# A change to a kernel

A Trainium2 kernel in raw Bass. Each change is traced through the code before it is run; then its result is given, and at the end why.

## The inputs

From the reference program:

~~~python
kernel_name = 'mk_dlrm_tower_d1_rec_r8_b8f143'
~~~

The reference program's inputs, by name, type and shape:

~~~text
dense_ctx: float32 [2048, 16]
ids: int32 [2048, 39]
tbl_0: float32 [1000, 32]
tbl_1: float32 [125000, 32]
tbl_2: float32 [12500, 32]
tbl_3: float32 [12500, 32]
tbl_4: float32 [1000, 32]
tbl_5: float32 [1250, 32]
tbl_6: float32 [1000, 32]
tbl_7: float32 [1000, 32]
tbl_8: float32 [12500, 32]
tbl_9: float32 [1000, 32]
tbl_10: float32 [1000, 32]
tbl_11: float32 [1000, 32]
tbl_12: float32 [1250, 32]
tbl_13: float32 [125000, 32]
tbl_14: float32 [1000, 32]
tbl_15: float32 [1000, 32]
tbl_16: float32 [125000, 32]
tbl_17: float32 [1250, 32]
tbl_18: float32 [125000, 32]
tbl_19: float32 [1250, 32]
tbl_20: float32 [1250, 32]
tbl_21: float32 [125000, 32]
tbl_22: float32 [125000, 32]
tbl_23: float32 [12500, 32]
tbl_24: float32 [1000, 32]
tbl_25: float32 [12500, 32]
tbl_26: float32 [1000, 32]
tbl_27: float32 [125000, 32]
tbl_28: float32 [1250, 32]
tbl_29: float32 [1000, 32]
tbl_30: float32 [1000, 32]
tbl_31: float32 [1000, 32]
tbl_32: float32 [1250, 32]
tbl_33: float32 [1000, 32]
tbl_34: float32 [1250, 32]
tbl_35: float32 [1250, 32]
tbl_36: float32 [1250, 32]
tbl_37: float32 [1000, 32]
tbl_38: float32 [12500, 32]
W_top1: float32 [757, 512]
b_top1: float32 [512]
W_top2: float32 [512, 256]
b_top2: float32 [256]
W_top3: float32 [256, 1]
L0_rec_w: float32 [32, 741, 32]
~~~

## The kernel

This version passes the check below.

~~~python
import numpy as np
import concourse.bass as bass
from concourse import mybir
from contextlib import ExitStack
P = 128
F = 39
D = 32
B = 2048
NB = 512
NT = B // NB
TPG = NB // P
C = P // D
NG = -(-F // C)
DENSE = 16
H1, H2 = 512, 256
PAIRS = F * (F - 1) // 2
def fields_in(g):
    return min(C, F - C * g)
def plan():
    units, steps, first_step = [], [], []
    for g in range(NG):
        first_step.append(len(steps))
        start = len(units)
        for gi in range(g + 1):
            js = range(C * g, C * g + fields_in(g))
            for j in js if gi < g else reversed(js):
                if C * gi < j:
                    units.append((g, gi, j))
        for u in range(start, len(units), 2):
            steps.append(list(range(u, min(u + 2, len(units)))))
    first_step.append(len(steps))
    return units, steps, first_step
UNITS, STEPS, FIRST_STEP = plan()
NU, NS = len(UNITS), len(STEPS)
STEP_OF = {u: n for n, us in enumerate(STEPS) for u in us}
UPT = P // C
NZ = -(-(PAIRS + DENSE) // P)
def place_sums():
    free = [(t, v % 4, C * (v // 4)) for t in range(NZ) for v in range(UPT)
            if not (t == NZ - 1 and v % 4 == 0 and C * (v // 4) < DENSE)]
    places, behind_two, behind_three = [], None, None
    for g, gi, j in UNITS:
        n = min(C, j - C * gi)
        if n == 1 and behind_three:
            place, behind_three = behind_three, None
        elif n == 2 and behind_two and behind_two[0] == free[0][0]:
            place, behind_two = behind_two, None
        else:
            place = free.pop(0)
            tile, quad, row = place
            if n == 2:
                behind_two = (tile, quad, row + 2)
            if n == 3 or (n == 2 and fields_in(g) < C):
                behind_three = (tile, quad, row + 3)
                behind_two = behind_two if n == 3 else None
        places.append(place)
    return places
PLACES = place_sums()
WP = 8
NP = NU // WP
SELW = 2 * D - 1
R = 5
assert NU % WP == 0 and NG % R == 0 and NG % 2 == 0
LEAD = 9
SPLIT_LAG = 0
def bring(steps_ahead, chunks_ahead):
    places = {}
    for g in range(2, NG):
        places.setdefault(max(FIRST_STEP[max(g - chunks_ahead, 1)], FIRST_STEP[g] - steps_ahead), []).append(g)
    return places
BRING_FIRST = bring(8, 1)
BRING = bring(LEAD, 2)
def at(t, per_group, n):
    return per_group * t + n
MLP = ([(1, m, k) for m in range(H1 // P) for k in range(NZ)]
       + [(2, m, k) for m in range(H2 // P) for k in range(H1 // P)]
       + [(3, 0, k) for k in range(H2 // P)])
LAYER_INPUTS = {1: NZ, 2: H1 // P, 3: H2 // P}
ITEM = {(1, m): m for m in range(H1 // P)} | {(2, m): H1 // P + m for m in range(H2 // P)} | {(3, 0): H1 // P + H2 // P}
NI = len(ITEM)
def mlp_pieces(batch):
    done = batch * 3 // 2
    return MLP[done:(batch + 1) * 3 // 2]
def last_step_with(gi):
    return max(STEP_OF[u] for u in range(NU) if UNITS[u][1] == gi)
def last_step_of_tile(tile):
    return max(STEP_OF[u] for u in range(NU) if PLACES[u][0] == tile)
def pieces_for(g):
    def needed(x):
        return -(-(STEPS[FIRST_STEP[x + 1] - 1][-1] + 1) // WP) if x >= 0 else 0
    return range(needed(g - 1), needed(g))
def tower(nc, tables, ids, dense, w, w1, b1, w2, b2, w3, sel_in, ident_in, y):
    F32, F32R, I32 = mybir.dt.float32, mybir.dt.float32r, mybir.dt.int32
    ALU, ACT = mybir.AluOpType, mybir.ActivationFunctionType
    IDX_A = 5 * C
    with ExitStack() as ctx:
        def sb(name, shape, dt=F32):
            return ctx.enter_context(nc.sbuf_tensor(name, shape, dt))
        def sem(name):
            return ctx.enter_context(nc.semaphore(name))
        w4 = sb("w4", [P, NU, P], F32R)
        e_rows = sb("e_rows", [P, R, TPG, P])
        eT = sb("eT", [P, NG, NB])
        parts = sb("parts", [P, 2, 2, NB], F32R)
        e4 = sb("e4", [P, 2, C, NB], F32R)
        prod = sb("prod", [P, 4, 2, NB])
        zT = sb("zT", [P, NZ, NB])
        h1 = sb("h1", [P, H1 // P, NB])
        w1s = sb("w1s", [P, NZ, H1])
        w2s = sb("w2s", [P, H1 // P, H2])
        w3s = sb("w3s", [P, H2 // P])
        b1s = sb("b1s", [P, H1 // P])
        b2s = sb("b2s", [P, H2 // P])
        sel = sb("sel", [P, SELW])
        ident = sb("ident", [P, P])
        dense_g = sb("dense_g", [P, TPG, DENSE])
        idx_a = sb("idx_a", [P, IDX_A * TPG], I32)
        idx_b = sb("idx_b", [P, (F - IDX_A) * TPG], I32)
        stage = h1[:, :, :].rearrange("p m n -> p (m n)").rearrange("p (s n) -> p s n", s=2)
        h2 = zT[:, NZ - H2 // P:NZ, :]
        y_sb = h1[0:1, 0, :]
        scratch = nc.dram_tensor("scratch", (2, C, 2, D, NB), F32, kind="Internal").ap()
        u_ps = ctx.enter_context(nc.psum_tensor("u_ps", [P, 2, 2, NB], F32))
        z_ps = ctx.enter_context(nc.psum_tensor("z_ps", [P, 2, NB], F32))
        t_ps = ctx.enter_context(nc.psum_tensor("t_ps", [P, NB], F32))
        m_ps = ctx.enter_context(nc.psum_tensor("m_ps", [P, NB], F32))
        s_const = sem("s_const")
        s_mlpw = sem("s_mlpw")
        s_idxa = sem("s_idxa")
        s_idxb = sem("s_idxb")
        s_dense = sem("s_dense")
        s_rows = [sem(f"s_rows{r}") for r in range(R)]
        s_tp = sem("s_tp")
        s_eh = sem("s_eh")
        s_et = sem("s_et")
        s_el = sem("s_el")
        s_scr = sem("s_scr")
        s_e4 = [sem("s_e40"), sem("s_e41")]
        s_stage = [sem("s_stage0"), sem("s_stage1")]
        s_wh = sem("s_wh")
        s_wl = sem("s_wl")
        s_held = sem("s_held")
        s_pad = sem("s_pad")
        s_u = sem("s_u")
        s_mul = sem("s_mul")
        s_red = sem("s_red")
        s_z = sem("s_z")
        s_zc = sem("s_zc")
        s_m = sem("s_m")
        s_mc = sem("s_mc")
        s_y = sem("s_y")
        ROWS = 16 * TPG
        E4 = 16 * 2
        E4_GROUP = E4 * NG // 2
        def rows_count(g):
            return ROWS * sum(fields_in(x) for x in range(g % R, g + 1, R))
        def rows_group(g):
            return rows_count(NG - R + g % R)
        def e4_count(g):
            return E4 * (g // 2 + 1)
        def hold(eng):
            eng.sem_inc(s_held, 1)
        block = ctx.enter_context(nc.Block())
        @block.gpsimd
        def _(pool):
            def group(t, first):
                for g in range(NG):
                    if g == 0:
                        pool.wait_ge(s_idxa, at(t, 16, 16))
                        hold(pool)
                    if C * g == IDX_A:
                        pool.wait_ge(s_idxb, at(t, 16, 16))
                        hold(pool)
                    if not first or g >= R:
                        pool.wait_ge(s_tp, at(t, NG, g - R + 1))
                        hold(pool)
                    for q in range(fields_in(g)):
                        f = C * g + q
                        idx, col = (idx_a, f * TPG) if f < IDX_A else (idx_b, (f - IDX_A) * TPG)
                        for n in range(TPG):
                            pool.indirect_dma_start(
                                e_rows[:, g % R, n, D * q:D * q + D], None, tables[f],
                                bass.IndirectOffsetOnAxis(ap=idx[:, col + n:col + n + 1], axis=0),
                            ).then_inc(s_rows[g % R], 16)
            group(0, True)
            with pool.Fori(1, NT) as t:
                group(t, False)
        @block.sync
        def _(sp):
            def load_piece(k):
                if k >= NP:
                    return
                if k >= 2:
                    sp.wait_ge(s_wl, k - 1)
                for r in range(4):
                    sp.dma_start(stage[D * r:D * r + D, k % 2, :],
                                 w[:, k * WP * P:(k + 1) * WP * P]).then_inc(s_stage[k % 2], 16)
            def stack_chunk(t, g, first):
                nj = fields_in(g)
                here = scratch[g % 2, 0:nj]
                if not first or g >= 2:
                    sp.wait_ge(s_e4[g % 2], at(t, E4_GROUP, e4_count(g) - E4))
                    hold(sp)
                sp.wait_ge(s_eh, at(t, NG, g + 1))
                hold(sp)
                sp.dma_start(here[:, 0], parts[0:D * nj, g % 2, 0, :].bitcast(F32)).then_inc(s_scr, 16)
                sp.wait_ge(s_el, at(t, NG, g + 1))
                hold(sp)
                sp.dma_start(here[:, 1], parts[0:D * nj, g % 2, 1, :].bitcast(F32)).then_inc(s_scr, 16)
                if not first or g >= 2:
                    sp.wait_ge(s_u, at(t, NS, FIRST_STEP[g - 1] if g >= 2 else FIRST_STEP[NG - 1 + g] - NS))
                    hold(sp)
                sp.wait_ge(s_scr, at(t, 32 * NG, 32 * (g + 1)))
                hold(sp)
                for r in range(2):
                    sp.dma_start(e4[2 * D * r:2 * D * (r + 1), g % 2, 0:nj, :].bitcast(F32),
                                 here.rearrange("j h a n -> (h a) j n")).then_inc(s_e4[g % 2], 16)
            def group(t, first):
                if not first:
                    sp.wait_ge(s_z, at(t, 1, 0))
                    hold(sp)
                    sp.wait_ge(s_tp, at(t, NG, 0))
                    hold(sp)
                dense_rows = dense[0:1] if first else dense[bass.ds(t, 1)]
                idx_rows = ids[0:1] if first else ids[bass.ds(t, 1)]
                next_rows = ids[1:2] if first else ids[bass.ds(t + 1, 1)]
                sp.dma_start(idx_b[:, :], idx_rows[:, :, IDX_A * TPG:].rearrange("t p n -> p (t n)")).then_inc(s_idxb, 16)
                sp.dma_start(dense_g[:, :, :], dense_rows.rearrange("t p n d -> p (t n) d")).then_inc(s_dense, 16)
                for g in range(NG):
                    if first:
                        for k in pieces_for(g):
                            load_piece(k + 2)
                    stack_chunk(t, g, first)
                    if C * (g + 1) == IDX_A:
                        sp.dma_start(idx_a[:, :], next_rows[:, :, 0:IDX_A * TPG].rearrange("t p n -> p (t n)")).then_inc(s_idxa, 16)
            sp.dma_start(idx_a[:, :], ids[0, :, 0:IDX_A * TPG]).then_inc(s_idxa, 16)
            sp.dma_start(ident[:, :], ident_in).then_inc(s_const, 16)
            load_piece(0)
            sp.dma_start(sel[:, :], sel_in).then_inc(s_const, 16)
            load_piece(1)
            group(0, True)
            with sp.Fori(1, NT) as t:
                group(t, False)
            sp.wait_ge(s_idxa, 16 * (NT + 1))
        @block.tensor
        def _(pe):
            def transpose_chunk(t, g, first):
                pe.wait_ge(s_rows[g % R], at(t, rows_group(g), rows_count(g)))
                if not first or g >= 1:
                    pe.wait_ge(s_et, at(t, NG, g))
                n = D * fields_in(g)
                for b in range(TPG):
                    last = nc.tensor.transpose(t_ps[0:n, b * P:b * P + P], e_rows[:, g % R, b, 0:n], ident[:, :])
                last.then_inc(s_tp, 1)
            def interact(t, n, first):
                g = UNITS[STEPS[n][0]][0]
                if n in FIRST_STEP:
                    pe.wait_ge(s_e4[g % 2], at(t, E4_GROUP, e4_count(g)))
                    if first:
                        pe.wait_ge(s_wl, max(pieces_for(g), default=0) + 1)
                if n >= 2:
                    pe.wait_ge(s_mul, at(t, NS, n - 1))
                for i, u in enumerate(STEPS[n]):
                    last = nc.tensor.matmul(u_ps[:, n % 2, i, :], w4[:, u, :], e4[:, g % 2, UNITS[u][2] - C * g, :],
                                            start=True, stop=True)
                last.then_inc(s_u, 1)
            def reduce(t, batch, first):
                pe.wait_ge(s_mul, at(t, NS, batch[-1] + 1))
                for n in batch:
                    for i, u in enumerate(STEPS[n]):
                        tile, quad, row = PLACES[u]
                        opens = (tile, quad) not in [x[:2] for x in PLACES[:u]]
                        closes = (tile, quad) not in [x[:2] for x in PLACES[u + 1:]] and (tile, quad) != (NZ - 1, 0)
                        if tile >= 2 and tile not in [x[0] for x in PLACES[:u]]:
                            pe.wait_ge(s_zc, at(t, NZ, tile - 1))
                        last = nc.tensor.matmul(z_ps[D * quad:D * quad + D, tile % 2, :],
                                                sel[:, D - 1 - row:2 * D - 1 - row], prod[:, n % 4, i, :],
                                                start=opens, stop=closes, skip_group_check=True)
                    last.then_inc(s_red, 1)
            def add_dense(t):
                pe.wait_ge(s_dense, at(t, 16, 16))
                for b in range(TPG):
                    last = nc.tensor.matmul(z_ps[0:DENSE, (NZ - 1) % 2, b * P:b * P + P], dense_g[:, b, :],
                                            ident[:, :], start=False, stop=b == TPG - 1, skip_group_check=True)
                last.then_inc(s_z, 1)
            def mlp_piece(t, layer, m, k):
                if (layer, m, k) == (1, 0, 0):
                    pe.wait_ge(s_mlpw, 16 * 5)
                    pe.wait_ge(s_zc, at(t, NZ, NZ))
                elif k == 0:
                    pe.wait_ge(s_mc, at(t, NI, ITEM[layer, m]))
                stop = k == LAYER_INPUTS[layer] - 1
                if layer == 1:
                    last = nc.tensor.matmul(m_ps[:, :], w1s[:, k, m * P:m * P + P], zT[:, k, :], start=k == 0, stop=stop)
                elif layer == 2:
                    last = nc.tensor.matmul(m_ps[:, :], w2s[:, k, m * P:m * P + P], h1[:, k, :], start=k == 0, stop=stop)
                else:
                    last = nc.tensor.matmul(m_ps[0:1, :], w3s[:, k:k + 1], h2[:, k, :], start=k == 0, stop=stop)
                if stop:
                    last.then_inc(s_m, 1)
            def group(t, first):
                transpose_chunk(t, 0, first)
                transpose_chunk(t, 1, first)
                for n in range(0, NS + 2, 2):
                    for x in range(n, min(n + 2, NS)):
                        for g in (BRING_FIRST if first else BRING).get(x, ()):
                            transpose_chunk(t, g, first)
                        interact(t, x, first)
                    if not first:
                        for piece in mlp_pieces(n // 2):
                            mlp_piece(t - 1, *piece)
                    if n >= 2:
                        reduce(t, range(n - 2, min(n, NS)), first)
                add_dense(t)
            pe.wait_ge(s_const, 32)
            group(0, True)
            with pe.Fori(1, NT) as t:
                group(t, False)
            for piece in MLP:
                mlp_piece(NT - 1, *piece)
        @block.scalar
        def _(act):
            def take_chunk(t, g, first):
                n = D * fields_in(g)
                if not first or g >= 2:
                    act.wait_ge(s_scr, at(t, 32 * NG, 32 * (g - 1)))
                act.wait_ge(s_tp, at(t, NG, g + 1))
                nc.scalar.copy(parts[0:n, g % 2, 0, :], t_ps[0:n, :]).then_inc(s_eh, 1)
                if not first:
                    act.wait_ge(s_mul, at(t, NS, last_step_with(g) + 1 - NS))
                nc.scalar.copy(eT[0:n, g, :], t_ps[0:n, :]).then_inc(s_et, 1)
            def weights_high(k):
                act.wait_ge(s_stage[k % 2], 64 * (k // 2 + 1))
                nc.scalar.copy(w4[:, k * WP:(k + 1) * WP, :].rearrange("p u n -> p (u n)"),
                               stage[:, k % 2, :]).then_inc(s_wh, 1)
            def take_z(t, tile, first):
                if tile < NZ - 1:
                    act.wait_ge(s_red, at(t, NS, last_step_of_tile(tile) + 1))
                else:
                    act.wait_ge(s_z, at(t, 1, 1))
                if not first and tile == 0:
                    act.wait_ge(s_m, at(t - 1, NI, H1 // P))
                nc.scalar.copy(zT[:, tile, :], z_ps[:, tile % 2, :]).then_inc(s_zc, 1)
            def take_mlp(t, layer, m, dst):
                act.wait_ge(s_m, at(t, NI, ITEM[layer, m] + 1))
                if layer == 1:
                    nc.scalar.activation(h1[:, m, :], m_ps[:, :], ACT.Relu, bias=b1s[:, m:m + 1]).then_inc(s_mc, 1)
                elif layer == 2:
                    nc.scalar.activation(h2[:, m, :], m_ps[:, :], ACT.Relu, bias=b2s[:, m:m + 1]).then_inc(s_mc, 1)
                else:
                    nc.scalar.copy(y_sb, m_ps[0:1, :]).then_inc(s_mc, 1)
                    act.wait_ge(s_mc, at(t, NI, NI))
                    act.sem_inc(s_held, 1)
                    act.dma_start(dst, y_sb).then_inc(s_y, 16)
            def group(t, first):
                if first:
                    for k in pieces_for(0):
                        weights_high(k)
                take_chunk(t, 0, first)
                if first:
                    for k in pieces_for(1):
                        weights_high(k)
                take_chunk(t, 1, first)
                for n in range(0, NS + 2, 2):
                    for x in (n, n + 1):
                        for g in (BRING_FIRST if first else BRING).get(x, ()):
                            if first:
                                for k in pieces_for(g):
                                    weights_high(k)
                            take_chunk(t, g, first)
                    if not first:
                        for layer, m, k in mlp_pieces(n // 2):
                            if k == LAYER_INPUTS[layer] - 1:
                                take_mlp(t - 1, layer, m, y[bass.ds(t - 1, 1), :])
                    for tile in range(NZ - 1):
                        if last_step_of_tile(tile) in (n - 2, n - 1):
                            take_z(t, tile, first)
                take_z(t, NZ - 1, first)
                if not first:
                    act.wait_ge(s_y, at(t, 16, 0))
            for dst, src in ((w1s[:, :, :], w1), (w2s[:, :, :], w2), (w3s[:, :], w3), (b1s[:, :], b1), (b2s[:, :], b2)):
                act.dma_start(dst, src).then_inc(s_mlpw, 16)
            group(0, True)
            act.wait_ge(s_mlpw, 16 * 5)
            with act.Fori(1, NT) as t:
                group(t, False)
            for layer, m in ITEM:
                take_mlp(NT - 1, layer, m, y[NT - 1:NT, :])
            act.wait_ge(s_y, 16 * NT)
        @block.vector
        def _(dve):
            def split_chunk(t, g, first):
                n = D * fields_in(g)
                dve.wait_ge(s_et, at(t, NG, g + 1))
                nc.vector.tensor_tensor(parts[0:n, g % 2, 1, :], eT[0:n, g, :], parts[0:n, g % 2, 0, :].bitcast(F32),
                                        ALU.subtract).then_inc(s_el, 1)
            def weights_low(k):
                dve.wait_ge(s_wh, k + 1)
                piece = w4[P // 2:P, k * WP:(k + 1) * WP, :].rearrange("p u n -> p (u n)")
                nc.vector.tensor_tensor(piece, stage[P // 2:P, k % 2, :], piece.bitcast(F32),
                                        ALU.subtract).then_inc(s_wl, 1)
            def multiply(t, n, first):
                dve.wait_ge(s_u, at(t, NS, n + 1))
                if n >= 4:
                    dve.wait_ge(s_red, at(t, NS, n - 3))
                elif n == 0 and not first:
                    dve.wait_ge(s_red, at(t, NS, 0))
                k = len(STEPS[n])
                gi = [UNITS[u][1] for u in STEPS[n]]
                e = eT[:, gi[0]:gi[-1] + 1, :]
                if k == 2 and gi[0] == gi[1]:
                    e = e.broadcast_to([P, 2, NB])
                nc.vector.tensor_tensor(prod[:, n % 4, 0:k, :], u_ps[:, n % 2, 0:k, :], e,
                                        ALU.mult).then_inc(s_mul, 1)
            def group(t, first):
                for g in (0, 1):
                    if first:
                        for k in pieces_for(g):
                            weights_low(k)
                    split_chunk(t, g, first)
                for n in range(NS):
                    for g in (BRING_FIRST if first else BRING).get(n - SPLIT_LAG, ()):
                        if first:
                            for k in pieces_for(g):
                                weights_low(k)
                        split_chunk(t, g, first)
                    multiply(t, n, first)
            nc.vector.memset(eT[D * fields_in(NG - 1):P, NG - 1, :], 0.0).then_inc(s_pad, 1)
            dve.wait_ge(s_pad, 1)
            group(0, True)
            with dve.Fori(1, NT) as t:
                group(t, False)
def kernel(**inputs):
    import numpy as _np
    import concourse.bacc as _bacc
    from concourse import mybir as _mybir
    from concourse.bass_utils import run_bass_kernel_spmd as _run
    nc = _bacc.Bacc("TRN2", target_bir_lowering=False, num_devices=1)
    arrays = {}
    def give(name, a):
        a = _np.ascontiguousarray(a)
        arrays[f"in_{name}_dram"] = a
        return nc.dram_tensor(f"in_{name}_dram", a.shape, _mybir.dt.from_np(a.dtype), kind="ExternalInput").ap()
    tables = [give(f"tbl_{f}", inputs[f"tbl_{f}"]) for f in range(F)]
    ids = _np.asarray(inputs["ids"])
    by_group = ids.reshape(NT, TPG, P, F).transpose(0, 2, 3, 1).reshape(NT, P, F * TPG)
    ids_in = give("ids", _np.concatenate([by_group, _np.zeros_like(by_group[:1])]))
    dense = _np.asarray(inputs["dense_ctx"]).reshape(NT, TPG, P, DENSE).transpose(0, 2, 1, 3)
    dense_in = give("dense", dense)
    w = _np.asarray(inputs["L0_rec_w"])
    w1 = _np.asarray(inputs["W_top1"])
    w_units = _np.zeros((D, NU, C, D), w.dtype)
    w1_rows = _np.zeros((NZ * P, H1), w1.dtype)
    for u, (g, gi, j) in enumerate(UNITS):
        tile, quad, row = PLACES[u]
        for q in range(min(C, j - C * gi)):
            i = C * gi + q
            pair = i * F - i * (i + 1) // 2 + j - i - 1
            w_units[:, u, q, :] = w[:, pair, :]
            w1_rows[tile * P + D * quad + row + q] = w1[pair]
    w1_rows[(NZ - 1) * P:(NZ - 1) * P + DENSE] = w1[PAIRS:]
    w_in = give("w", w_units.reshape(D, NU * P))
    w1_in = give("w1", w1_rows.reshape(NZ, P, H1).transpose(1, 0, 2))
    w2_in = give("w2", _np.asarray(inputs["W_top2"]).reshape(H1 // P, P, H2).transpose(1, 0, 2))
    w3_in = give("w3", _np.asarray(inputs["W_top3"]).reshape(H2 // P, P).T)
    b1_in = give("b1", _np.asarray(inputs["b_top1"]).reshape(H1 // P, P).T)
    b2_in = give("b2", _np.asarray(inputs["b_top2"]).reshape(H2 // P, P).T)
    sel = _np.zeros((P, SELW), _np.float32)
    for p in range(P):
        sel[p, D - 1 + p // D] = 1.0
    sel_in = give("sel", sel)
    ident_in = give("ident", _np.eye(P, dtype=_np.float32))
    y = nc.dram_tensor("out_y_dram", (NT, NB), _mybir.dt.float32, kind="ExternalOutput").ap()
    tower(nc, tables, ids_in, dense_in, w_in, w1_in, b1_in, w2_in, b2_in, w3_in, sel_in, ident_in, y)
    r = _run(nc, [arrays], core_ids=[0])
    return r.results[0]["out_y_dram"].reshape(B, 1)
~~~

## The check

Each version is built for the chip and then run in the instruction-level simulator with its race detector on. The run must end, and the outputs must be finite and agree with the reference within bounds. A version can fail by a data race, a semaphore race, a deadlock, NaN or inf, wrong values, a read of memory that it has not written, or a refusal by the build. The simulator fills memory that was never written with NaN and refuses most reads of bytes that still belong to an earlier tile.

## Change 1, to the kernel above

~~~diff
--- before.py
+++ after.py
@@ -61,15 +61,12 @@
 SELW = 2 * D - 1
 R = 5
 assert NU % WP == 0 and NG % R == 0 and NG % 2 == 0
-LEAD = 9
+SMALL = 3
+STEPS_BEFORE = 10
 SPLIT_LAG = 0
-def bring(steps_ahead, chunks_ahead):
-    places = {}
-    for g in range(2, NG):
-        places.setdefault(max(FIRST_STEP[max(g - chunks_ahead, 1)], FIRST_STEP[g] - steps_ahead), []).append(g)
-    return places
-BRING_FIRST = bring(8, 1)
-BRING = bring(LEAD, 2)
+BRING = {}
+for g in range(2, NG):
+    BRING.setdefault(FIRST_STEP[g - 1] + (0 if g - 1 <= SMALL else STEPS_BEFORE), []).append(g)
 def at(t, per_group, n):
     return per_group * t + n
 MLP = ([(1, m, k) for m in range(H1 // P) for k in range(NZ)]
@@ -85,10 +82,13 @@
     return max(STEP_OF[u] for u in range(NU) if UNITS[u][1] == gi)
 def last_step_of_tile(tile):
     return max(STEP_OF[u] for u in range(NU) if PLACES[u][0] == tile)
-def pieces_for(g):
-    def needed(x):
-        return -(-(STEPS[FIRST_STEP[x + 1] - 1][-1] + 1) // WP) if x >= 0 else 0
-    return range(needed(g - 1), needed(g))
+def pieces_with(g):
+    def until(x):
+        return min(NP, 2 + 3 * x) if x >= 0 else 0
+    assert g + 1 == NG or WP * until(g) > STEPS[FIRST_STEP[g + 2] - 1][-1]
+    return range(until(g - 1), until(g))
+def pieces_until(g):
+    return pieces_with(g - 1).stop if g else 1
 def tower(nc, tables, ids, dense, w, w1, b1, w2, b2, w3, sel_in, ident_in, y):
     F32, F32R, I32 = mybir.dt.float32, mybir.dt.float32r, mybir.dt.int32
     ALU, ACT = mybir.AluOpType, mybir.ActivationFunctionType
@@ -227,10 +227,10 @@
                 sp.dma_start(idx_b[:, :], idx_rows[:, :, IDX_A * TPG:].rearrange("t p n -> p (t n)")).then_inc(s_idxb, 16)
                 sp.dma_start(dense_g[:, :, :], dense_rows.rearrange("t p n d -> p (t n) d")).then_inc(s_dense, 16)
                 for g in range(NG):
+                    stack_chunk(t, g, first)
                     if first:
-                        for k in pieces_for(g):
+                        for k in pieces_with(g):
                             load_piece(k + 2)
-                    stack_chunk(t, g, first)
                     if C * (g + 1) == IDX_A:
                         sp.dma_start(idx_a[:, :], next_rows[:, :, 0:IDX_A * TPG].rearrange("t p n -> p (t n)")).then_inc(s_idxa, 16)
             sp.dma_start(idx_a[:, :], ids[0, :, 0:IDX_A * TPG]).then_inc(s_idxa, 16)
@@ -257,7 +257,7 @@
                 if n in FIRST_STEP:
                     pe.wait_ge(s_e4[g % 2], at(t, E4_GROUP, e4_count(g)))
                     if first:
-                        pe.wait_ge(s_wl, max(pieces_for(g), default=0) + 1)
+                        pe.wait_ge(s_wl, pieces_until(g))
                 if n >= 2:
                     pe.wait_ge(s_mul, at(t, NS, n - 1))
                 for i, u in enumerate(STEPS[n]):
@@ -303,7 +303,7 @@
                 transpose_chunk(t, 1, first)
                 for n in range(0, NS + 2, 2):
                     for x in range(n, min(n + 2, NS)):
-                        for g in (BRING_FIRST if first else BRING).get(x, ()):
+                        for g in BRING.get(x, ()):
                             transpose_chunk(t, g, first)
                         interact(t, x, first)
                     if not first:
@@ -353,21 +353,18 @@
                     act.sem_inc(s_held, 1)
                     act.dma_start(dst, y_sb).then_inc(s_y, 16)
             def group(t, first):
-                if first:
-                    for k in pieces_for(0):
-                        weights_high(k)
-                take_chunk(t, 0, first)
-                if first:
-                    for k in pieces_for(1):
-                        weights_high(k)
-                take_chunk(t, 1, first)
+                for g in (0, 1):
+                    take_chunk(t, g, first)
+                    if first:
+                        for k in pieces_with(g):
+                            weights_high(k)
                 for n in range(0, NS + 2, 2):
                     for x in (n, n + 1):
-                        for g in (BRING_FIRST if first else BRING).get(x, ()):
+                        for g in BRING.get(x, ()):
+                            take_chunk(t, g, first)
                             if first:
-                                for k in pieces_for(g):
+                                for k in pieces_with(g):
                                     weights_high(k)
-                            take_chunk(t, g, first)
                     if not first:
                         for layer, m, k in mlp_pieces(n // 2):
                             if k == LAYER_INPUTS[layer] - 1:
@@ -414,16 +411,16 @@
                                         ALU.mult).then_inc(s_mul, 1)
             def group(t, first):
                 for g in (0, 1):
+                    split_chunk(t, g, first)
                     if first:
-                        for k in pieces_for(g):
+                        for k in pieces_with(g):
                             weights_low(k)
-                    split_chunk(t, g, first)
                 for n in range(NS):
-                    for g in (BRING_FIRST if first else BRING).get(n - SPLIT_LAG, ()):
+                    for g in BRING.get(n - SPLIT_LAG, ()):
+                        split_chunk(t, g, first)
                         if first:
-                            for k in pieces_for(g):
+                            for k in pieces_with(g):
                                 weights_low(k)
-                        split_chunk(t, g, first)
                     multiply(t, n, first)
             nc.vector.memset(eT[D * fields_in(NG - 1):P, NG - 1, :], 0.0).then_inc(s_pad, 1)
             dve.wait_ge(s_pad, 1)
~~~

### Trace

1. Hunks in order.
- Constants: `LEAD`, `BRING_FIRST` and two-chunk-ahead `BRING` give way to one `BRING` keyed by `FIRST_STEP[g - 1] + (0 or 10)`. It sets where chunks 2..9 enter the PE, ACT and DVE streams.
- `pieces_for` becomes `pieces_with` (with an assert) and `pieces_until`. They decide which pieces of `w4` travel with which chunk.
- SP: `stack_chunk` now precedes `load_piece(k + 2)`. Touches `stage`, `s_stage`, `s_wl`, `scratch`, `e4`.
- PE `interact`: the `s_wl` threshold is `pieces_until(g)`.
- PE loop: one `BRING` for all groups.
- ACT: `take_chunk` before `weights_high`, for chunks 0, 1 and the rest.
- DVE: `split_chunk` before `weights_low`, likewise.

2. Plan numbers. NG = 10. Units per chunk are 3, 7, 11, 15, 19, 23, 27, 31, 35, 29, so NU = 200 and NP = 25. Cumulative units are 3, 10, 21, 36, 55, 78, 105, 136, 171, 200. Steps per chunk are 2, 4, 6, 8, 10, 12, 14, 16, 18, 15, so `FIRST_STEP` = 0, 2, 6, 12, 20, 30, 42, 56, 72, 90, 105 and NS = 105.

3. `BRING` keys: g=2 at 2, g=3 at 6, g=4 at 12, g=5 at 20+10 = 30, g=6 at 40, g=7 at 52, g=8 at 66, g=9 at 82. All differ and all are even. Chunk 5 arrives exactly at its own first step, 30; no chunk arrives later than that. The module-level loop variable `g` shadows nothing, since every function using `g` has it as a parameter or local.

4. Does the assert fire? `until` gives 2, 5, 8, 11, 14, 17, 20, 23, 25, 25. `WP * until(g)` against the last unit of chunk g+1: 16>9, 40>20, 64>35, 88>54, 112>77, 136>104, 160>135, 184>170, 200>199. For g=9 the first clause holds. `FIRST_STEP[g + 2]` is at most index 10, which exists. It never fires. Sum of pieces: ranges 0-1, 2-4, 5-7, 8-10, 11-13, 14-16, 17-19, 20-22, 23-24, empty: all 25, once each.

5. Does PE read `w4` before it is written? `pe.wait_ge(s_wl, pieces_until(g))` gives 1, 2, 5, 8, 11, 14, 17, 20, 23, 25. Chunk needs in pieces are 1, 2, 3, 5, 7, 10, 14, 17, 22, 25. Each threshold is at least the need, so no unwritten or half-corrected weight is read.

6. Stale names: `pieces_for`, `BRING_FIRST` and `LEAD` each had uses in SP, PE, ACT and DVE; every one is replaced in the diff.

7. Start of the stage ring. Loads 0 and 1 are issued before `group(0, True)`. SP then runs `stack_chunk(0)`, which needs `s_eh`>=1 and `s_el`>=1. ACT now copies chunk 0 first and DVE splits it first, so neither waits for weights. SP then issues load 2 (`s_wl`>=1) and load 3 (`s_wl`>=2), both met by DVE's pieces 0 and 1. PE transposes chunk 1 after `s_et`>=1; ACT takes it after pieces 0, 1. DVE splits it, SP runs `stack_chunk(1)` with no `s_u` wait, then loads 4, 5, 6 needing `s_wl`>=3, 4, 5. DVE's `weights_low(4)` needs load 4, which waits only for `weights_low(2)`, and piece 2 was already loaded. No cycle at this point.

8. Can the third piece of a chunk close a cycle? In chunk g, ACT and DVE reach piece `until(g-1)+2`, whose load SP issues only after `stack_chunk(g)`. That waits for `s_u >= FIRST_STEP[g - 1]`, while DVE stands ahead of `multiply(n)`.
- g=2, n=2: `s_u`>=2 needed; DVE has already multiplied step 1, so `s_u` is at least 2.
- g=3, n=6: `s_u`>=6 needed; step 5 was multiplied.
- g=5, n=30: `s_u`>=20 needed, 30 reached.
- g=7, n=52: 42 needed, 52 reached.
- g=8: pieces 23 and 24 only, both loaded with chunk 7.
The placement key is never below `FIRST_STEP[g-1]`, so the wait is always met before DVE blocks. `s_e4` for chunk g-2 comes from earlier SP work. The cycle does not form.

9. PE at x=30 is the tightest place: `transpose_chunk(5)`, then `interact(30)` waiting for chunk 5 in `e4`. ACT must reach `take_chunk(5)` without anything PE does later. ACT iteration 28 waits in `take_z` for `s_red` of steps 26 or 27 at most, and in `take_mlp` for pieces PE issued in iteration 28; both precede x=30 on PE. In iteration 30 the chunk is ACT's first item. DVE splits at n=30 before `multiply(30)` and needs only `s_et`. SP then has `s_eh`, `s_el`, `s_u`>=20 and goes. `s_wl`>=14 was supplied with chunk 4 at n=12. PE stalls for a time, but is released. The same order holds in later groups, where no pieces exist.

10. PE at x=6: `transpose_chunk(3)` waits `s_et`>=3, then `interact(6)` waits for chunk 2 in `e4`. SP needs `s_u`>=2, chunk 2's copy, done by ACT, and its split, done by DVE at n=2. `s_rows` for chunk g>=5 needs the gather's `s_tp` >= g-4, long past.

11. Stage overwrite: `load_piece(k)` waits `s_wl` >= k-1, meaning piece k-2 of the same slot was read by ACT (`s_wh` precedes `s_wl`) and by DVE. Each slot has its own semaphore and one piece in flight, so the full 64 per piece cannot be made of another piece's increments. The Trainium skill's DMA page warns of exactly that sharing; here it is absent.

12. `parts` reuse: ACT waits `s_scr` >= 32(g-1), all DMAs of chunk g-2, the low one following `s_el`. `e4` reuse: `s_u` guards readers of chunk g-2. `scratch` reuse: `s_e4`. `t_ps`: `s_et`. None of these depends on placement.

13. `eT` for chunk g is first multiplied at or after `FIRST_STEP[g]`; DVE has passed `s_et` >= g+1 in `split_chunk`, placed before that `multiply` even for n=30. Overwriting in later t is held by `s_mul` for the last use.

14. `stage` aliases `h1`. All pieces are converted by DVE at n=66 of the first group. The first `h1` write in t=1 follows `s_m`, hence PE work behind `s_zc`, and those sums come after DVE's multiplies beyond step 66. Ordered.

15. `idx_a` reload at g=4 still follows `stack_chunk(4)`, whose `s_eh`>=5 implies the gathers of fields 0..19 landed. Its relation to weight loads is immaterial.

16. Weighing: no fault found. The riskiest new ordering is DVE blocking on a third weight piece whose load now sits behind `stack_chunk(g)`; `sp.wait_ge(s_u, ... FIRST_STEP[g - 1] ...)` is already met because `BRING` places chunk g no earlier than `FIRST_STEP[g - 1]`. Chunk 5's late arrival costs only time. The forecast is a pass.

Verdict before the run: it passes the check (chance of passing: 93 in 100).

### Result

The version deadlocked.

~~~text
DeadlockException: Deadlock detected!
simulate(): machine quiescent with 7 timeline(s) still parked — deadlock:
  Core 0: SP waits for ACT, ACT waits for PE, PE waits for SP.
  The program has branches, so an instruction said to be still to come may never run.
  Core 0: SP is stuck at I-1463 (EventSemaphore, just before kernel.py:206): s_eh (Sem111) is 15 and must be >= 16. ACT I-3351 (TensorCopy, kernel.py:328) adds 1 on each pass of its loop, and ACT is stuck in that loop at I-3422; 9 more instructions would add to it.
  Core 0: ACT is stuck at I-3422 (TensorCopy, kernel.py:343): s_m (Sem128) is 3 and must be >= 4. PE I-2318 (Matmult, kernel.py:294) adds 1 on each pass of its loop, and PE is stuck in that loop at I-2538; 13 more instructions would add to it.
  Core 0: PE is stuck at I-2538 (RegisterAlu, just before kernel.py:264): s_e41 (Sem116) is 224 and must be >= 256. SP I-1385 (DMACopy, kernel.py:216) adds 16 on each pass of its loop, and SP is stuck in that loop at I-1463; 9 more instructions would add to it.
  Core 0: PL is stuck at I-602 (EventSemaphore, just before kernel.py:181): s_tp (Sem110) is 16 and must be >= 17. PE I-2228 (Matmult, kernel.py:253) adds 1 on each pass of its loop, and PE is stuck in that loop at I-2538; 9 more instructions would add to it.
  Core 0: DVE is stuck at I-4104 (TensorTensor, kernel.py:392): s_et (Sem112) is 15 and must be >= 16. ACT I-3357 (TensorCopy, kernel.py:331) adds 1 on each pass of its loop, and ACT is stuck in that loop at I-3422; 9 more instructions would add to it.
~~~

## Trying a fix

The stall is in the loop pass `t` = 1. PE's 256 on `s_e41` is chunk 5 at `interact(30)`; SP's 16 on `s_eh` is ACT's copy of that chunk. ACT's 4 on `s_m` is `act.wait_ge(s_m, at(t - 1, NI, H1 // P))` in `take_z`, a wait step 9 overlooked. Tile 0's last unit lies in step 20, so ACT waits there in iteration 22. The fourth count comes with MLP piece 24, in batch 15, which PE issues after `interact(30)` and `interact(31)`. The new `BRING` puts chunk 5 at 20 + 10 = 30, behind that wait on ACT; the old one had 21. The repair must bring chunk 5 before iteration 22's `take_z`. `SMALL = 4` gives key 20 and moves no other chunk; the wait itself protects `zT` and must stay.

~~~diff
--- before.py
+++ after.py
@@ -62,5 +62,5 @@
 R = 5
 assert NU % WP == 0 and NG % R == 0 and NG % 2 == 0
-SMALL = 3
+SMALL = 4
 STEPS_BEFORE = 10
 SPLIT_LAG = 0
~~~

Chunk 5 now enters at 20, so ACT copies it before waiting in iteration 22, and PE can pass step 30 and issue batch 15. Chunk 6 stays at 40, needed at 42, after that wait is released. The new risk is pieces 14 to 16 at step 20 of the first group: load 16 follows `stack_chunk(5)`, whose `s_u` of 20 is met by steps 0 to 19. A pass is expected; a hidden race in later passes remains possible. Chance of passing: 91 in 100.

The patched version passed the check.

The pass confirms that with chunk 5 at step 20 the wait cycle is gone; the patched version was not run on a chip. The patch cures the fault and gives up chunk 5's ten-step delay, keeping it for chunks 6 to 9. "The repair must bring chunk 5 before iteration 22's `take_z`" is too strong: issuing the last layer-1 piece before `interact(30)`, or taking tile 0 later, could also break the cycle.

## Why change 1 failed

The rule comes from the code: each engine's stream stops at an unmet wait, so a producer placed behind a wait must not be needed, directly or through other engines, before the increment that meets that wait. Before the change, `bring(LEAD, 2)` let ACT take chunk 5 in its n=20 trip, ahead of tile 0. These are the program's own semaphore waits, so a chip would hang too (not run).

The trace in hindsight. Step 9 went wrong. It named the right place, x=30, but rested on "ACT iteration 28 waits in `take_z` for `s_red` of steps 26 or 27 at most, and in `take_mlp` for pieces PE issued in iteration 28; both precede x=30 on PE". That holds for iteration 28, where no tile is taken, but it looked at that iteration alone and assumed that `take_z` waits only on `s_red`; the line under `if not first and tile == 0` adds another wait. Dividing the 24 layer-1 pieces at three per two batches would have shown where PE meets it.

Its sentence "The same order holds in later groups, where no pieces exist" is false: no weight pieces are left there, but the MLP of the previous group runs there, and tile 0's wait needs its piece 24. Step 16's "Chunk 5's late arrival costs only time" falls with it. So does step 9's "PE stalls for a time, but is released".

The counts in steps 2 to 5 hold, and the weight ring traced in steps 7 and 8 plays no part in the reported cycle. Step 6 is right that no stale name is left, but only `pieces_for` was used in all four streams: `BRING_FIRST` was used in PE, ACT and DVE, and `LEAD` only in `bring(LEAD, 2)`.

To carry over. When a change delays a producer within engine streams that run in order, list every wait that the engine running the producer passes before the new position, including waits conditional on `not first`, compute at which loop trip the other engine issues each matching increment, and check that it does not need the producer before then.
